# A change to a kernel

A Trainium2 kernel in Tile for eight cores. Each change is traced through the code before it is run; then its result is given, and at the end why.

## The inputs

From the reference program:

~~~python
kernel_name = 'mk_seq_postln_d1_jaxref_r4_5de41b'
~~~

The reference program's inputs, by name, type and shape, before any split over the cores:

~~~text
L0_attn_embedded: bfloat16 [8, 512, 256]
L0_attn_Wq: bfloat16 [256, 256]
L0_attn_bq: bfloat16 [256]
L0_attn_Wk: bfloat16 [256, 256]
L0_attn_bk: bfloat16 [256]
L0_attn_Wv: bfloat16 [256, 256]
L0_attn_bv: bfloat16 [256]
L0_attn_gamma: bfloat16 [256]
L0_attn_beta: bfloat16 [256]
L0_ffn_w1_w: bfloat16 [1024, 256]
L0_ffn_w1_s: bfloat16 [1024]
L0_ffn_w2_w: bfloat16 [1024, 256]
L0_ffn_w2_s: bfloat16 [1024]
L0_ffn_h1_w: bfloat16 [1024, 1024]
L0_ffn_h1_s: bfloat16 [1024]
L0_ffn_h2_w: bfloat16 [1024, 1024]
L0_ffn_h2_s: bfloat16 [1024]
L0_ffn_w3_w: bfloat16 [256, 1024]
L0_ffn_w3_s: bfloat16 [256]
~~~

## The kernel

This version passes the check below.

~~~python
import concourse.bass as bass
from concourse import mybir
from concourse.masks import make_identity
BF = mybir.dt.bfloat16
F32 = mybir.dt.float32
ACT = mybir.ActivationFunctionType
ALU = mybir.AluOpType
AX = mybir.AxisListType
def input_shard_spec():
    return {"L0_attn_embedded": (("core_a", "core_b", "hbm"), None, None)}
def kernel(tc, ins, outs):
    nc = tc.nc
    out = outs[0]
    x_d = ins["L0_attn_embedded"][0]
    SC = 1.0 / float(512.0 ** 0.5)
    EPS = 1e-5
    from contextlib import ExitStack
    with ExitStack() as es:
        cp = es.enter_context(tc.sbuf_pool(name="consts", bufs=1))
        wp = es.enter_context(tc.sbuf_pool(name="weights", bufs=1))
        ap_ = es.enter_context(tc.sbuf_pool(name="acts", bufs=1))
        pp = es.enter_context(tc.sbuf_pool(name="probs", bufs=3))
        tp = es.enter_context(tc.sbuf_pool(name="tmp", bufs=2))
        ps_s = es.enter_context(tc.psum_pool(name="ps_s", bufs=3))
        ps_t = es.enter_context(tc.psum_pool(name="ps_t", bufs=3))
        ps_a = es.enter_context(tc.psum_pool(name="ps_a", bufs=1))
        ps_m = es.enter_context(tc.psum_pool(name="ps_m", bufs=1))
        ET = mybir.EngineType
        es.enter_context(tc.manual_schedule(engines={ET.PE, ET.Activation, ET.DVE, ET.Pool, ET.SP}))
        wqP = wp.tile([128, 2, 16, 32], BF, name="wqP")
        wkP = wp.tile([128, 2, 16, 32], BF, name="wkP")
        wvP = wp.tile([128, 2, 16, 32], BF, name="wvP")
        nc.gpsimd.memset(wqP[:], 0.0)
        nc.vector.memset(wkP[:], 0.0)
        nc.gpsimd.memset(wvP[:], 0.0)
        def wload(name, d, rows, cols):
            t = wp.tile([128, cols // 128, rows], BF, name=name)
            nc.sync.dma_start_transpose(out=t[:], in_=d)
            return t
        xT = wload("xT", x_d, 512, 256)
        wqT = wload("wqT", ins["L0_attn_Wq"][:, :], 256, 256)
        wkT = wload("wkT", ins["L0_attn_Wk"][:, :], 256, 256)
        wvT = wload("wvT", ins["L0_attn_Wv"][:, :], 256, 256)
        w1T = wload("w1T", ins["L0_ffn_w1_w"][:, :], 1024, 256)
        w2T = wload("w2T", ins["L0_ffn_w2_w"][:, :], 1024, 256)
        h1T = wload("h1T", ins["L0_ffn_h1_w"][:, :], 1024, 1024)
        h2T = wload("h2T", ins["L0_ffn_h2_w"][:, :], 1024, 1024)
        w3T = wload("w3T", ins["L0_ffn_w3_w"][:, :], 256, 1024)
        brow = cp.tile([1, 2, 16, 32], BF, name="brow")
        nc.vector.memset(brow[:], 0.0)
        nc.vector.memset(brow[:, 1, :, 16:17], 1.0)
        nc.scalar.dma_start(out=brow[:, 0, :, 0:16], in_=ins["L0_attn_bq"][:].rearrange("(o h d) -> o h d", o=1, d=16))
        nc.scalar.dma_start(out=brow[:, 1, :, 0:16], in_=ins["L0_attn_bk"][:].rearrange("(o h d) -> o h d", o=1, d=16))
        bvb = cp.tile([128, 16, 32], BF, name="bvb")
        nc.gpsimd.memset(bvb[:], 0.0)
        nc.gpsimd.memset(bvb[:, :, 16:17], 1.0)
        nc.scalar.dma_start(
            out=bvb[:, :, 0:16],
            in_=ins["L0_attn_bv"][:].rearrange("(h d) -> h d", d=16).partition_broadcast(128))
        x_sb = ap_.tile([128, 4, 256], BF, name="x_sb")
        nc.gpsimd.dma_start(out=x_sb[:], in_=x_d.rearrange("(t p) c -> p t c", p=128))
        scr = cp.tile([32, 128], BF, name="scr")
        for i, n in enumerate(["w1_s", "w2_s", "h1_s", "h2_s"]):
            nc.gpsimd.dma_start(out=scr[8 * i:8 * i + 8, :], in_=ins["L0_ffn_" + n][:].rearrange("(a b) -> a b", b=128))
        gam = cp.tile([128, 256], BF, name="gam")
        bet = cp.tile([128, 256], BF, name="bet")
        w3s = cp.tile([128, 256], BF, name="w3s")
        nc.gpsimd.dma_start(out=gam[:], in_=ins["L0_attn_gamma"][:].partition_broadcast(128))
        nc.gpsimd.dma_start(out=bet[:], in_=ins["L0_attn_beta"][:].partition_broadcast(128))
        nc.gpsimd.dma_start(out=w3s[:], in_=ins["L0_ffn_w3_s"][:].partition_broadcast(128))
        ident = cp.tile([128, 128], BF, name="ident")
        make_identity(nc, ident[:])
        one1 = cp.tile([1, 1], BF, name="one1")
        nc.vector.memset(one1[:], 1.0)
        mps = [cp.tile([128, 4, 32], BF, name="mpad%d" % i) for i in range(3)]
        for m_ in mps:
            nc.vector.memset(m_[:], 0.0)
        vone = cp.tile([128, 32], BF, name="vone")
        nc.vector.memset(vone[:], 0.0)
        nc.vector.memset(vone[:, 16:17], 1.0)
        mhalf = cp.tile([128, 1], F32, name="mhalf")
        nc.vector.memset(mhalf[:], -0.5)
        def padw(P_, T_, eng):
            o, i = P_[:, :, :, 0:16], T_[:].rearrange("p a (h d) -> p a h d", d=16)
            if eng is nc.scalar:
                eng.copy(o, i)
            else:
                eng.tensor_copy(o, i)
        bps = ps_m.tile([128, 8], F32, name="mm")
        for j in range(2):
            for g in range(4):
                nc.tensor.matmul(bps[:, 4 * j + g:4 * j + g + 1],
                                 brow[:, j, 4 * g:4 * g + 4, :].rearrange("p h d -> p (h d)"), one1[:],
                                 start=True, stop=True)
        bcol = cp.tile([128, 8], F32, name="bcol")
        nc.vector.tensor_copy(bcol[:], bps[:])
        scol = cp.tile([128, 32], F32, name="scol")
        def mk_scol():
            sps = ps_m.tile([128, 32], BF, name="mm")
            nc.tensor.transpose(sps[:], scr[:], ident[0:32, 0:32])
            nc.scalar.copy(scol[:], sps[:])
        qT = ap_.tile([128, 4, 512], BF, name="qT")
        kT = ap_.tile([128, 4, 512], BF, name="kT")
        qA = ap_.tile([128, 4, 512], BF, name="qA")
        vF = ap_.tile([128, 4, 16, 32], BF, name="vF")
        vZ = ap_.tile([128, 4, 16, 32], BF, name="vZ")
        nc.gpsimd.memset(vZ[:], 0.0)
        def proj_qk(dst, wP, j, g, pool, nm, eng):
            p = pool.tile([128, 512], F32, name=nm)
            for a in range(2):
                nc.tensor.matmul(p[:], wP[:, a, 4 * g:4 * g + 4, :].rearrange("p h d -> p (h d)"), xT[:, a, :],
                                 start=(a == 0), stop=(a == 1))
            bias = bcol[:, 4 * j + g:4 * j + g + 1]
            if eng is nc.scalar:
                nc.scalar.activation(dst[:, g, :], p[:], ACT.Identity, bias=bias)
            else:
                nc.vector.tensor_scalar(out=dst[:, g, :], in0=p[:], scalar1=bias, scalar2=None, op0=ALU.add)
        def proj_v(kt):
            p = ps_t.tile([128, 512], F32, name="st")
            for a in range(2):
                nc.tensor.matmul(p[:], xT[:, a, kt * 128:(kt + 1) * 128],
                                 wvP[:, a].rearrange("p h d -> p (h d)"), start=(a == 0), stop=(a == 1))
            nc.vector.tensor_add(vF[:, kt].rearrange("p h d -> p (h d)"), p[:], bvb[:].rearrange("p h d -> p (h d)"))
            nc.gpsimd.tensor_copy(vZ[:, kt, :, 0:16], vF[:, kt, :, 0:16])
        def s_head(u, hh):
            g, qt = divmod(u, 4)
            r = slice(32 * hh, 32 * hh + 32)
            s = ps_s.tile([128, 512], F32, name="s")
            nc.tensor.matmul(s[:], qT[r, g, qt * 128:(qt + 1) * 128], kT[r, g, :], start=True, stop=True)
            nc.vector.tensor_reduce(out=mps[u % 3][:, hh, 16:17], in_=s[:], axis=AX.X, op=ALU.max, negate=True)
        def q_part(u):
            g, qt = divmod(u, 4)
            c = slice(qt * 128, qt * 128 + 128)
            p = ps_m.tile([128, 128], F32, name="mm")
            nc.tensor.matmul(p[:], mps[u % 3][:].rearrange("p h d -> p (h d)"), ident[:], start=True, stop=False)
            nc.tensor.matmul(p[:], ident[:], qT[:, g, c], start=False, stop=True)
            nc.scalar.copy(qA[:, g, c], p[:])
        avs = [None] * 4
        Ps = {}
        def t_head(u, hh):
            g, qt = divmod(u, 4)
            c = slice(qt * 128, qt * 128 + 128)
            if hh == 0:
                Ps[u] = pp.tile([128, 4, 4, 128], BF, name="P")
            r = slice(32 * hh, 32 * hh + 32)
            st = ps_t.tile([128, 4, 128], F32, name="st")
            for kt in range(4):
                nc.tensor.matmul(st[:, kt, :], kT[r, g, kt * 128:(kt + 1) * 128], qA[r, g, c], start=True, stop=True)
            nc.scalar.activation(Ps[u][:, hh], st[:], ACT.Exp, scale=SC)
        Pms = {}
        def mask(u):
            g, qt = divmod(u, 4)
            Pms[u] = pp.tile([128, 4, 128], BF, name="Pm")
            nc.gpsimd.affine_select(out=Pms[u][:], in_=Ps[u][:, :, qt, :], pattern=[[0, 4], [-1, 128]],
                                    compare_op=ALU.is_ge, fill=0.0, base=0, channel_multiplier=1)
        def av_part(u):
            g, qt = divmod(u, 4)
            if qt == 0:
                avs[g] = ps_a.tile([128, 512], F32, name="av")
            av = avs[g]
            c = slice(qt * 128, qt * 128 + 128)
            P, Pm = Ps.pop(u), Pms.pop(u)
            mms = [(kt, "F" if kt > qt else "1", False) for kt in range(4)] + [(qt, "Z", True)]
            for n, (kt, w, masked) in enumerate(mms):
                for hh in range(4):
                    r = slice(32 * hh, 32 * hh + 32)
                    W = vone[:] if w == "1" else (vF if w == "F" else vZ)[:, kt, 4 * g + hh, :]
                    nc.tensor.matmul(av[r, c], W, Pm[:, hh, :] if masked else P[:, hh, kt, :],
                                     start=(n == 0), stop=(n == 4), skip_group_check=True)
        x1 = ap_.tile([128, 4, 256], BF, name="x1")
        x1T = ap_.tile([128, 2, 512], BF, name="x1T")
        xb = ap_.tile([128, 4, 256], F32, name="xb")
        def stats(src):
            st6 = tp.tile([128, 6], F32, name="st6")
            mv = tp.tile([128, 2], F32, name="mv")
            rs = tp.tile([128, 1], F32, name="rs")
            nc.vector.bn_stats(st6[:], src)
            nc.vector.bn_aggr(mv[:], st6[:])
            nc.vector.tensor_scalar(out=rs[:], in0=mv[:, 1:2], scalar1=EPS, scalar2=None, op0=ALU.add)
            nc.gpsimd.tensor_tensor(out=rs[:], in0=rs[:], in1=mhalf[:], op=ALU.pow)
            return mv, rs
        def z_steps(g):
            T = {}
            def e(f):
                return f
            def tr():
                T["zt"] = tp.tile([128, 16, 32], F32, name="zt")
                nc.vector.transpose(out=T["zt"][:], in_=avs[g][:].rearrange("p (t j) -> p j t", j=16))
            def rec():
                T["rd"] = tp.tile([128, 16, 1], F32, name="rd")
                nc.vector.reciprocal(T["rd"][:], T["zt"][:, :, 16:17])
            def mul():
                T["y"] = tp.tile([128, 16, 16], F32, name="y")
                nc.vector.tensor_mul(T["y"][:], T["zt"][:, :, 0:16], T["rd"][:].to_broadcast([128, 16, 16]))
                T["yf"] = T["y"][:].rearrange("p j d -> p (j d)")
            def add():
                (nc.vector if g == 3 else nc.gpsimd).tensor_tensor(out=T["yf"], in0=T["yf"], in1=x_sb[:, g, :], op=ALU.add)
            def mkstats(key):
                def bn():
                    T["st6"] = tp.tile([128, 6], F32, name="st6")
                    nc.vector.bn_stats(T["st6"][:], T[key])
                def agg():
                    T["mv"] = tp.tile([128, 2], F32, name="mv")
                    nc.vector.bn_aggr(T["mv"][:], T["st6"][:])
                def rs():
                    T["rs"] = tp.tile([128, 1], F32, name="rs")
                    nc.vector.tensor_scalar(out=T["rs"][:], in0=T["mv"][:, 1:2], scalar1=EPS, scalar2=None, op0=ALU.add)
                    nc.gpsimd.tensor_tensor(out=T["rs"][:], in0=T["rs"][:], in1=mhalf[:], op=ALU.pow)
                return [bn, agg, rs]
            def n1():
                T["yn"] = tp.tile([128, 256], F32, name="yn")
                T["ynf"] = T["yn"][:]
                nc.vector.scalar_tensor_tensor(out=T["ynf"], in0=T["yf"], scalar=T["mv"][:, 0:1], in1=gam[:],
                                               op0=ALU.subtract, op1=ALU.mult)
            def n2():
                nc.vector.scalar_tensor_tensor(out=T["ynf"], in0=T["ynf"], scalar=T["rs"][:], in1=xb[:, g, :],
                                               op0=ALU.mult, op1=ALU.add)
            def n3():
                nc.vector.tensor_scalar(out=x1[:, g, :], in0=T["ynf"], scalar1=T["mv"][:, 0:1], scalar2=T["rs"][:],
                                        op0=ALU.subtract, op1=ALU.mult)
            def pt():
                T["p"] = ps_m.tile([128, 2, 128], BF, name="mm")
                for a in range(2):
                    nc.tensor.transpose(T["p"][:, a, :], x1[:, g, a * 128:(a + 1) * 128], ident[:])
            def cp_():
                nc.scalar.copy(x1T[:, :, g * 128:(g + 1) * 128], T["p"][:])
            nop = lambda: None
            if g == 3:
                return [tr, rec, mul, add] + mkstats("yf") + [n1, n2] + mkstats("ynf") + [n3, pt, cp_]
            return [tr, rec, mul, add, nop] + mkstats("yf") + [n1, n2] + mkstats("ynf") + [nop, n3, nop, pt, cp_]
        hA = ap_.tile([128, 8, 512], BF, name="hA")
        hB = ap_.tile([128, 8, 512], BF, name="hB")
        mine = ap_.tile([128, 4, 256], BF, name="mine")
        def l1(f, ot):
            tk = slice(f * 256, f * 256 + 256)
            oc = slice(ot * 128, ot * 128 + 128)
            ab = ps_s.tile([128, 2, 256], F32, name="s")
            for w, W in enumerate((w1T, w2T)):
                for a in range(2):
                    nc.tensor.matmul(ab[:, w, :], W[:, a, oc], x1T[:, a, tk], start=(a == 0), stop=(a == 1))
            si = tp.tile([128, 256], F32, name="si")
            nc.scalar.activation(si[:], ab[:, 0, :], ACT.Silu, scale=scol[:, ot:ot + 1])
            nc.vector.scalar_tensor_tensor(out=hA[:, ot, tk], in0=ab[:, 1, :], scalar=scol[:, 8 + ot:9 + ot], in1=si[:],
                                           op0=ALU.mult, op1=ALU.mult)
        def hid(f, src, W, dst, so, o2):
            tk = slice(f * 256, f * 256 + 256)
            p = ps_t.tile([128, 2, 256], F32, name="st")
            for i in range(2):
                ot = 2 * o2 + i
                for k in range(8):
                    nc.tensor.matmul(p[:, i, :], W[:, k, ot * 128:ot * 128 + 128], src[:, k, tk], start=(k == 0), stop=(k == 7))
            for i in range(2):
                ot = 2 * o2 + i
                nc.scalar.activation(dst[:, ot, tk], p[:, i, :], ACT.Gelu, scale=scol[:, so + ot:so + ot + 1])
        def w3(g):
            o = ps_s.tile([128, 256], F32, name="s")
            for k in range(8):
                nc.tensor.matmul(o[:], hA[:, k, g * 128:g * 128 + 128], w3T[:, k, :], start=(k == 0), stop=(k == 7))
            y = tp.tile([128, 256], F32, name="yo")
            nc.vector.tensor_mul(y[:], o[:], w3s[:])
            nc.vector.tensor_add(y[:], y[:], x1[:, g, :])
            mv, rs = stats(y[:])
            nc.vector.tensor_scalar(out=mine[:, g, :], in0=y[:], scalar1=mv[:, 0:1], scalar2=rs[:],
                                    op0=ALU.subtract, op1=ALU.mult)
        padw(wqP, wqT, nc.vector)
        padw(wkP, wkT, nc.scalar)
        proj_qk(qT, wqP, 0, 0, ps_s, "s", nc.scalar)
        proj_qk(kT, wkP, 1, 0, ps_t, "st", nc.vector)
        padw(wvP, wvT, nc.gpsimd)
        for hh in range(4):
            s_head(0, hh)
        proj_qk(qT, wqP, 0, 1, ps_t, "st", nc.scalar)
        for hh in range(4):
            s_head(1, hh)
            if hh == 0:
                q_part(0)
            if hh == 1:
                proj_qk(kT, wkP, 1, 1, ps_t, "st", nc.scalar)
        for kt in range(4):
            proj_v(kt)
        mk_scol()
        later = [[] for _ in range(64 + 32)]
        for i, g in enumerate((2, 3)):
            later[4 + 4 * i].append(lambda g=g: proj_qk(qT, wqP, 0, g, ps_t, "st", nc.scalar))
            later[6 + 4 * i].append(lambda g=g: proj_qk(kT, wkP, 1, g, ps_t, "st", nc.scalar))
        for g in range(4):
            later[12 * g].append(lambda g=g: nc.gpsimd.tensor_tensor(
                out=xb[:, g, :], in0=x_sb[:, g, :], in1=bet[:], op=ALU.add))
        for g in range(4):
            base = 4 * (4 * g + 4) + 3
            for i, f in enumerate(z_steps(g)):
                later[base + i].append(f)
        for u in range(17):
            for h in range(4):
                if u + 2 < 16:
                    s_head(u + 2, (h + 2) % 4)
                if u < 16:
                    t_head(u, h)
                if h == 2 and u > 0:
                    av_part(u - 1)
                if h == 1 and u + 1 < 16:
                    q_part(u + 1)
                if h == 3 and u < 16:
                    mask(u)
                for f in later[4 * u + h]:
                    f()
        fl = [f for l in later[68:] for f in l]
        def nxt():
            if fl:
                fl.pop(0)()
        every = ap_.tile([128, 8, 4, 256], BF, name="every")
        for f in range(2):
            for ot in range(8):
                l1(f, ot)
                nxt()
            for o2 in range(4):
                hid(f, hA, h1T, hB, 16, o2)
                for _ in range(4):
                    nxt()
            for o2 in range(4):
                hid(f, hB, h2T, hA, 24, o2)
            for t in range(2):
                w3(2 * f + t)
            with tc.collective(replica_groups=[list(range(8))], shared_outs=[every[:, :, 2 * f:2 * f + 2, :]], sems=1) as cc:
                (recv,) = cc.sems
                dst = every[:, :, 2 * f:2 * f + 2, :]
                cc.remote_dma_broadcast_einops(dst.rearrange("p r t c -> p r (t c)"),
                                               mine[:, 2 * f:2 * f + 2, :].rearrange("p t c -> p (t c)"),
                                               remote_sem=recv, repeat="R p f -> S p R f")
                cc.wait_inc(recv, 16, acquire=[dst])
            for r in range(8):
                nc.sync.dma_start(out=out[r][256 * f:256 * f + 256, :].rearrange("(t p) c -> p t c", p=128), in_=every[:, r, 2 * f:2 * f + 2, :])
~~~

## The check

Each version is built for the chip and then run in the instruction-level simulator with its race detector on. The run must end, and the outputs must be finite and agree with the reference within bounds. A version can fail by a data race, a semaphore race, a deadlock, NaN or inf, wrong values, a read of memory that it has not written, or a refusal by the build. The simulator fills memory that was never written with NaN and refuses most reads of bytes that still belong to an earlier tile. Tile gives a tile its slot at its first write; tiles of one tag take their slots in the order in which the code first writes them, while other ready work may be reordered; a deadlock over slots is found when the kernel is built. The race detector takes semaphore waits and drains, with what follows from them, as order. Queue order serves between TensorE's matmuls and transposes, except in the row-tile case below; on another engine it does not order a compute instruction's write after an earlier compute instruction's read, whatever the distance. It also counts as data races, when nothing orders them, two engines on one PSUM bank and 32-partition quadrant, reads included; two matmuls from different row tiles of one tiling mode into one bank and quadrant; and two Pool instructions in which different Q7 cores both read or both write the same 16 partitions, the cores being counted from each operand's start partition. A wait on an engine's compute instruction covers its earlier compute instructions. Most reads of SBUF or PSUM bytes last written under another tensor's name are refused, padding included.

## Change 1, to the kernel above

~~~diff
--- before.py
+++ after.py
@@ -22,7 +22,8 @@
         pp = es.enter_context(tc.sbuf_pool(name="probs", bufs=3))
         tp = es.enter_context(tc.sbuf_pool(name="tmp", bufs=2))
         ps_s = es.enter_context(tc.psum_pool(name="ps_s", bufs=3))
-        ps_t = es.enter_context(tc.psum_pool(name="ps_t", bufs=3))
+        ps_t = es.enter_context(tc.psum_pool(name="ps_t", bufs=2))
+        ps_f = es.enter_context(tc.psum_pool(name="ps_f", bufs=1))
         ps_a = es.enter_context(tc.psum_pool(name="ps_a", bufs=1))
         ps_m = es.enter_context(tc.psum_pool(name="ps_m", bufs=1))
         ET = mybir.EngineType
@@ -51,12 +52,12 @@
         nc.vector.memset(brow[:, 1, :, 16:17], 1.0)
         nc.scalar.dma_start(out=brow[:, 0, :, 0:16], in_=ins["L0_attn_bq"][:].rearrange("(o h d) -> o h d", o=1, d=16))
         nc.scalar.dma_start(out=brow[:, 1, :, 0:16], in_=ins["L0_attn_bk"][:].rearrange("(o h d) -> o h d", o=1, d=16))
-        bvb = cp.tile([128, 16, 32], BF, name="bvb")
-        nc.gpsimd.memset(bvb[:], 0.0)
-        nc.gpsimd.memset(bvb[:, :, 16:17], 1.0)
-        nc.scalar.dma_start(
-            out=bvb[:, :, 0:16],
-            in_=ins["L0_attn_bv"][:].rearrange("(h d) -> h d", d=16).partition_broadcast(128))
+        bvr = cp.tile([1, 16, 32], BF, name="bvr")
+        nc.vector.memset(bvr[:], 0.0)
+        nc.vector.memset(bvr[:, :, 16:17], 1.0)
+        nc.scalar.dma_start(out=bvr[:, :, 0:16], in_=ins["L0_attn_bv"][:].rearrange("(o h d) -> o h d", o=1, d=16))
+        or1 = cp.tile([1, 128], BF, name="or1")
+        nc.vector.memset(or1[:], 1.0)
         x_sb = ap_.tile([128, 4, 256], BF, name="x_sb")
         nc.gpsimd.dma_start(out=x_sb[:], in_=x_d.rearrange("(t p) c -> p t c", p=128))
         scr = cp.tile([32, 128], BF, name="scr")
@@ -95,10 +96,14 @@
         bcol = cp.tile([128, 8], F32, name="bcol")
         nc.vector.tensor_copy(bcol[:], bps[:])
         scol = cp.tile([128, 32], F32, name="scol")
+        s1h = cp.tile([128, 8], F32, name="s1h")
+        s12 = cp.tile([128, 8], F32, name="s12")
         def mk_scol():
             sps = ps_m.tile([128, 32], BF, name="mm")
             nc.tensor.transpose(sps[:], scr[:], ident[0:32, 0:32])
-            nc.scalar.copy(scol[:], sps[:])
+            nc.vector.tensor_copy(scol[:], sps[:])
+            nc.vector.tensor_scalar(out=s1h[:], in0=scol[:, 0:8], scalar1=0.5, scalar2=None, op0=ALU.mult)
+            nc.vector.tensor_mul(s12[:], s1h[:], scol[:, 8:16])
         qT = ap_.tile([128, 4, 512], BF, name="qT")
         kT = ap_.tile([128, 4, 512], BF, name="kT")
         qA = ap_.tile([128, 4, 512], BF, name="qA")
@@ -119,8 +124,9 @@
             p = ps_t.tile([128, 512], F32, name="st")
             for a in range(2):
                 nc.tensor.matmul(p[:], xT[:, a, kt * 128:(kt + 1) * 128],
-                                 wvP[:, a].rearrange("p h d -> p (h d)"), start=(a == 0), stop=(a == 1))
-            nc.vector.tensor_add(vF[:, kt].rearrange("p h d -> p (h d)"), p[:], bvb[:].rearrange("p h d -> p (h d)"))
+                                 wvP[:, a].rearrange("p h d -> p (h d)"), start=(a == 0), stop=False)
+            nc.tensor.matmul(p[:], or1[:], bvr[:].rearrange("p h d -> p (h d)"), start=False, stop=True)
+            nc.scalar.copy(vF[:, kt].rearrange("p h d -> p (h d)"), p[:])
             nc.gpsimd.tensor_copy(vZ[:, kt, :, 0:16], vF[:, kt, :, 0:16])
         def s_head(u, hh):
             g, qt = divmod(u, 4)
@@ -180,22 +186,22 @@
             nc.gpsimd.tensor_tensor(out=rs[:], in0=rs[:], in1=mhalf[:], op=ALU.pow)
             return mv, rs
         def z_steps(g):
+            fast = g in (1, 3)
             T = {}
-            def e(f):
-                return f
             def tr():
                 T["zt"] = tp.tile([128, 16, 32], F32, name="zt")
                 nc.vector.transpose(out=T["zt"][:], in_=avs[g][:].rearrange("p (t j) -> p j t", j=16))
             def rec():
                 T["rd"] = tp.tile([128, 16, 1], F32, name="rd")
                 nc.vector.reciprocal(T["rd"][:], T["zt"][:, :, 16:17])
+            eng = nc.vector if fast else nc.gpsimd
             def mul():
                 T["y"] = tp.tile([128, 16, 16], F32, name="y")
-                nc.vector.tensor_mul(T["y"][:], T["zt"][:, :, 0:16], T["rd"][:].to_broadcast([128, 16, 16]))
+                eng.tensor_tensor(out=T["y"][:], in0=T["zt"][:, :, 0:16], in1=T["rd"][:].to_broadcast([128, 16, 16]), op=ALU.mult)
                 T["yf"] = T["y"][:].rearrange("p j d -> p (j d)")
             def add():
-                (nc.vector if g == 3 else nc.gpsimd).tensor_tensor(out=T["yf"], in0=T["yf"], in1=x_sb[:, g, :], op=ALU.add)
-            def mkstats(key):
+                eng.tensor_tensor(out=T["yf"], in0=T["yf"], in1=x_sb[:, g, :], op=ALU.add)
+            def mkstats(key, nm):
                 def bn():
                     T["st6"] = tp.tile([128, 6], F32, name="st6")
                     nc.vector.bn_stats(T["st6"][:], T[key])
@@ -206,42 +212,68 @@
                     T["rs"] = tp.tile([128, 1], F32, name="rs")
                     nc.vector.tensor_scalar(out=T["rs"][:], in0=T["mv"][:, 1:2], scalar1=EPS, scalar2=None, op0=ALU.add)
                     nc.gpsimd.tensor_tensor(out=T["rs"][:], in0=T["rs"][:], in1=mhalf[:], op=ALU.pow)
-                return [bn, agg, rs]
-            def n1():
+                def nmr():
+                    T["nm"] = tp.tile([128, 1], F32, name="nm")
+                    nc.vector.scalar_tensor_tensor(out=T["nm"][:], in0=T["mv"][:, 0:1], scalar=-1.0, in1=T["rs"][:],
+                                                   op0=ALU.mult, op1=ALU.mult)
+                return [bn, agg, rs] + ([nmr] if nm else [])
+            def yn():
                 T["yn"] = tp.tile([128, 256], F32, name="yn")
                 T["ynf"] = T["yn"][:]
+            def n1f():
+                yn()
                 nc.vector.scalar_tensor_tensor(out=T["ynf"], in0=T["yf"], scalar=T["mv"][:, 0:1], in1=gam[:],
                                                op0=ALU.subtract, op1=ALU.mult)
-            def n2():
+            def n2f():
                 nc.vector.scalar_tensor_tensor(out=T["ynf"], in0=T["ynf"], scalar=T["rs"][:], in1=xb[:, g, :],
                                                op0=ALU.mult, op1=ALU.add)
-            def n3():
+            def n3f():
                 nc.vector.tensor_scalar(out=x1[:, g, :], in0=T["ynf"], scalar1=T["mv"][:, 0:1], scalar2=T["rs"][:],
                                         op0=ALU.subtract, op1=ALU.mult)
+            def n1s():
+                yn()
+                nc.scalar.activation(T["ynf"], T["yf"], ACT.Identity, bias=T["nm"][:], scale=T["rs"][:])
+            def n2s():
+                nc.gpsimd.tensor_tensor(out=T["ynf"], in0=T["ynf"], in1=gam[:], op=ALU.mult)
+                nc.gpsimd.tensor_tensor(out=T["ynf"], in0=T["ynf"], in1=xb[:, g, :], op=ALU.add)
+            def n3s():
+                nc.scalar.activation(x1[:, g, :], T["ynf"], ACT.Identity, bias=T["nm"][:], scale=T["rs"][:])
             def pt():
                 T["p"] = ps_m.tile([128, 2, 128], BF, name="mm")
                 for a in range(2):
                     nc.tensor.transpose(T["p"][:, a, :], x1[:, g, a * 128:(a + 1) * 128], ident[:])
             def cp_():
                 nc.scalar.copy(x1T[:, :, g * 128:(g + 1) * 128], T["p"][:])
-            nop = lambda: None
-            if g == 3:
-                return [tr, rec, mul, add] + mkstats("yf") + [n1, n2] + mkstats("ynf") + [n3, pt, cp_]
-            return [tr, rec, mul, add, nop] + mkstats("yf") + [n1, n2] + mkstats("ynf") + [nop, n3, nop, pt, cp_]
+            def nop():
+                pass
+            if fast:
+                return [tr, rec, mul, add] + mkstats("yf", False) + [n1f, n2f] + mkstats("ynf", False) + [n3f, pt, cp_]
+            return ([tr, rec, mul, add, nop, nop] + mkstats("yf", True) + [nop, n1s, n2s, nop, nop]
+                    + mkstats("ynf", True) + [nop, n3s, nop, pt, cp_])
         hA = ap_.tile([128, 8, 512], BF, name="hA")
         hB = ap_.tile([128, 8, 512], BF, name="hB")
         mine = ap_.tile([128, 4, 256], BF, name="mine")
-        def l1(f, ot):
+        def l1(f, ot, pool, nm):
             tk = slice(f * 256, f * 256 + 256)
             oc = slice(ot * 128, ot * 128 + 128)
-            ab = ps_s.tile([128, 2, 256], F32, name="s")
-            for w, W in enumerate((w1T, w2T)):
-                for a in range(2):
-                    nc.tensor.matmul(ab[:, w, :], W[:, a, oc], x1T[:, a, tk], start=(a == 0), stop=(a == 1))
-            si = tp.tile([128, 256], F32, name="si")
-            nc.scalar.activation(si[:], ab[:, 0, :], ACT.Silu, scale=scol[:, ot:ot + 1])
-            nc.vector.scalar_tensor_tensor(out=hA[:, ot, tk], in0=ab[:, 1, :], scalar=scol[:, 8 + ot:9 + ot], in1=si[:],
-                                           op0=ALU.mult, op1=ALU.mult)
+            T = {}
+            def mm():
+                T["ab"] = pool.tile([128, 2, 256], F32, name=nm)
+                for w, W in enumerate((w1T, w2T)):
+                    for a in range(2):
+                        nc.tensor.matmul(T["ab"][:, w, :], W[:, a, oc], x1T[:, a, tk], start=(a == 0), stop=(a == 1))
+            def act():
+                T["t"] = tp.tile([128, 256], F32, name="si", bufs=3)
+                nc.scalar.activation(T["t"][:], T["ab"][:, 0, :], ACT.Tanh, scale=s1h[:, ot:ot + 1])
+                T["b"] = tp.tile([128, 256], BF, name="sb", bufs=3)
+                nc.scalar.activation(T["b"][:], T["ab"][:, 1, :], ACT.Copy, scale=s12[:, ot:ot + 1])
+            def dve():
+                T["u"] = tp.tile([128, 256], BF, name="su", bufs=3)
+                nc.vector.scalar_tensor_tensor(out=T["u"][:], in0=T["t"][:], scalar=1.0, in1=T["ab"][:, 0, :],
+                                               op0=ALU.add, op1=ALU.mult)
+            def pool_():
+                nc.gpsimd.tensor_tensor(out=hA[:, ot, tk], in0=T["u"][:], in1=T["b"][:], op=ALU.mult)
+            return [mm, act, dve, pool_]
         def hid(f, src, W, dst, so, o2):
             tk = slice(f * 256, f * 256 + 256)
             p = ps_t.tile([128, 2, 256], F32, name="st")
@@ -252,16 +284,39 @@
             for i in range(2):
                 ot = 2 * o2 + i
                 nc.scalar.activation(dst[:, ot, tk], p[:, i, :], ACT.Gelu, scale=scol[:, so + ot:so + ot + 1])
-        def w3(g):
-            o = ps_s.tile([128, 256], F32, name="s")
-            for k in range(8):
-                nc.tensor.matmul(o[:], hA[:, k, g * 128:g * 128 + 128], w3T[:, k, :], start=(k == 0), stop=(k == 7))
-            y = tp.tile([128, 256], F32, name="yo")
-            nc.vector.tensor_mul(y[:], o[:], w3s[:])
-            nc.vector.tensor_add(y[:], y[:], x1[:, g, :])
-            mv, rs = stats(y[:])
-            nc.vector.tensor_scalar(out=mine[:, g, :], in0=y[:], scalar1=mv[:, 0:1], scalar2=rs[:],
-                                    op0=ALU.subtract, op1=ALU.mult)
+        w3S = wp.tile([128, 8, 256], BF, name="w3S")
+        def w3_mm(o, g, ks):
+            if ks[0] == 0:
+                nc.tensor.matmul(o[:], ident[:], x1[:, g, :], start=True, stop=False)
+            for k in ks:
+                nc.tensor.matmul(o[:], hA[:, k, g * 128:g * 128 + 128], w3S[:, k, :], start=False, stop=(k == 7))
+        def w3_fin(os_, gs):
+            st6 = [tp.tile([128, 6], F32, name="st6") for _ in gs]
+            mv = [tp.tile([128, 2], F32, name="mv") for _ in gs]
+            rs = [tp.tile([128, 1], F32, name="rs") for _ in gs]
+            R = range(len(gs))
+            for i in R:
+                nc.vector.bn_stats(st6[i][:], os_[i][:])
+            for i in R:
+                nc.vector.bn_aggr(mv[i][:], st6[i][:])
+            for i in R:
+                nc.vector.tensor_scalar(out=rs[i][:], in0=mv[i][:, 1:2], scalar1=EPS, scalar2=None, op0=ALU.add)
+            for i in R:
+                nc.gpsimd.tensor_tensor(out=rs[i][:], in0=rs[i][:], in1=mhalf[:], op=ALU.pow)
+            for i in R:
+                nc.vector.tensor_scalar(out=mine[:, gs[i], :], in0=os_[i][:], scalar1=mv[i][:, 0:1], scalar2=rs[i][:],
+                                        op0=ALU.subtract, op1=ALU.mult)
+        every = ap_.tile([128, 8, 4, 256], BF, name="every")
+        def send(g0, n):
+            dst = every[:, :, g0:g0 + n, :]
+            with tc.collective(replica_groups=[list(range(8))], shared_outs=[dst], sems=1) as cc:
+                (recv,) = cc.sems
+                cc.remote_dma_broadcast_einops(dst.rearrange("p r t c -> p r (t c)"),
+                                               mine[:, g0:g0 + n, :].rearrange("p t c -> p (t c)"),
+                                               remote_sem=recv, repeat="R p f -> S p R f")
+                cc.wait_inc(recv, 16, acquire=[dst])
+            for g in range(g0, g0 + n):
+                nc.sync.dma_start(out=out[:, 128 * g:128 * g + 128, :].rearrange("r p c -> p r c"), in_=every[:, :, g, :])
         padw(wqP, wqT, nc.vector)
         padw(wkP, wkT, nc.scalar)
         proj_qk(qT, wqP, 0, 0, ps_s, "s", nc.scalar)
@@ -286,10 +341,23 @@
         for g in range(4):
             later[12 * g].append(lambda g=g: nc.gpsimd.tensor_tensor(
                 out=xb[:, g, :], in0=x_sb[:, g, :], in1=bet[:], op=ALU.add))
+        for k2 in range(4):
+            later[16 + 6 * k2].append(lambda k2=k2: nc.gpsimd.tensor_tensor(
+                out=w3S[:, 2 * k2:2 * k2 + 2, :], in0=w3T[:, 2 * k2:2 * k2 + 2, :],
+                in1=w3s[:].rearrange("p (o c) -> p o c", o=1).to_broadcast([128, 2, 256]), op=ALU.mult))
+        zend = 0
         for g in range(4):
             base = 4 * (4 * g + 4) + 3
-            for i, f in enumerate(z_steps(g)):
+            st = z_steps(g)
+            if (base + len(st) - 2) % 4 == 0:
+                st.insert(-2, lambda: None)
+            for i, f in enumerate(st):
                 later[base + i].append(f)
+            if g == 1:
+                zend = base + i
+        for ot in range(8):
+            for i, f in enumerate(l1(0, ot, ps_f, "f")):
+                later[zend + 2 + 3 * ot + i].append(f)
         for u in range(17):
             for h in range(4):
                 if u + 2 < 16:
@@ -304,29 +372,36 @@
                     mask(u)
                 for f in later[4 * u + h]:
                     f()
-        fl = [f for l in later[68:] for f in l]
-        def nxt():
-            if fl:
-                fl.pop(0)()
-        every = ap_.tile([128, 8, 4, 256], BF, name="every")
-        for f in range(2):
-            for ot in range(8):
-                l1(f, ot)
-                nxt()
-            for o2 in range(4):
-                hid(f, hA, h1T, hB, 16, o2)
-                for _ in range(4):
-                    nxt()
-            for o2 in range(4):
-                hid(f, hB, h2T, hA, 24, o2)
-            for t in range(2):
-                w3(2 * f + t)
-            with tc.collective(replica_groups=[list(range(8))], shared_outs=[every[:, :, 2 * f:2 * f + 2, :]], sems=1) as cc:
-                (recv,) = cc.sems
-                dst = every[:, :, 2 * f:2 * f + 2, :]
-                cc.remote_dma_broadcast_einops(dst.rearrange("p r t c -> p r (t c)"),
-                                               mine[:, 2 * f:2 * f + 2, :].rearrange("p t c -> p (t c)"),
-                                               remote_sem=recv, repeat="R p f -> S p R f")
-                cc.wait_inc(recv, 16, acquire=[dst])
-            for r in range(8):
-                nc.sync.dma_start(out=out[r][256 * f:256 * f + 256, :].rearrange("(t p) c -> p t c", p=128), in_=every[:, r, 2 * f:2 * f + 2, :])
+        for l in later[68:]:
+            for f in l:
+                f()
+        def l1b(o2):
+            A, B = l1(1, 2 * o2, ps_s, "s"), l1(1, 2 * o2 + 1, ps_s, "s")
+            for a, b in zip(A, B):
+                a()
+                b()
+        for o2 in range(4):
+            hid(0, hA, h1T, hB, 16, o2)
+        l1b(0)
+        for o2 in range(4):
+            hid(0, hB, h2T, hA, 24, o2)
+            if o2 < 3:
+                l1b(o2 + 1)
+        hid(1, hA, h1T, hB, 16, 0)
+        oA = [ps_s.tile([128, 256], F32, name="s") for _ in range(2)]
+        for t in range(2):
+            w3_mm(oA[t], t, range(8))
+        w3_fin(oA, [0, 1])
+        send(0, 2)
+        for o2 in range(1, 4):
+            hid(1, hA, h1T, hB, 16, o2)
+        for o2 in range(4):
+            hid(1, hB, h2T, hA, 24, o2)
+        oB = [ps_s.tile([128, 256], F32, name="s") for _ in range(2)]
+        for t in range(2):
+            w3_mm(oB[t], 2 + t, range(6))
+        for t in range(2):
+            w3_mm(oB[t], 2 + t, range(6, 8))
+        w3_fin(oB, [2, 3])
+        send(2, 1)
+        send(3, 1)
~~~

### Trace

**Step 1, the hunks.**
- Pools: `ps_t` goes from 3 to 2 buffers and a new `ps_f` has 1.
- `bvb` [128,16,32] is replaced by a row `bvr` [1,16,32] and a row `or1` [1,128].
- `mk_scol` evacuates on VectorE and derives `s1h` and `s12`.
- `proj_v` adds a K=1 bias matmul and evacuates on ScalarE.
- `z_steps`: groups 0 and 2 take a Pool/ScalarE path with a new tag `nm`; groups 1 and 3 stay on VectorE.
- `l1` becomes four closures, Tanh in place of Silu, with tags `si`, `sb`, `su` at 3 buffers.
- `w3` becomes `w3_mm` and `w3_fin`, with `w3S` = `w3T`*`w3s` made on Pool.
- `send` replaces the inline collective; it is called three times.
- `later` gains the `w3S` steps, an inserted no-op and `l1(0, ...)`. The tail is reordered.

**Step 2, PSUM space.** Each tile is one bank or less: 3 + 2 + 1 + 1 + 1 = 8 banks, exactly the eight available. In SBUF, `w3S` adds 4 KiB per partition and the small tags about 3 KiB. Weights come to about 59 KiB, acts to 64, probs to 15, tmp to about 14, far below 208.

**Step 3, does `ps_t` with two slots wedge?** Every "st" user (`proj_qk`, `proj_v`, `t_head`, `hid`) emits its evacuation right after its matmuls, before the next "st" is written. No third live tile is needed.

**Step 4, `proj_v`.** The group is a=0 with `start=True`, a=1 with neither flag, then `matmul(p[:], or1[:], bvr...)` with `stop=True`. Shapes are [1,128] and [1,512] into [128,512], one bank. `or1` is all ones and `bvr` is zero except the biases and column 16 = 1. The `wvP` columns 16..31 are zero from the memset, so `vF[..., 16]` = 1, as `bvb` gave. Do the different K sizes form a row-tile conflict? The K=1 matmul sits at row tile 0 and the others fill the array. No two different row tiles of one mode write the bank, so queue order serves. The later reuse of that bank by `t_head` row tiles 32..96 comes after the ScalarE evacuation.

**Step 5, `ps_m` with one slot.** The danger is `q_part` falling between `pt` and `cp_`: its matmul would wait for a ScalarE copy queued behind its own. `q_part` runs at h=1, before `later` of that slot. Slow list length: 6+4+5+4+5 = 24. For g=0 base is 19, `pt` at 41, `cp_` at 42. Slot 41 is 1 mod 4, so `q_part(11)` precedes `pt` and the next one is at 45. Fast length: 4+3+2+3+3 = 15, and (35+13) % 4 = 0, so a no-op goes in at -2. Then `pt` is at 49 and `cp_` at 50, while `q_part` is at 49 (before) and 53. For g=2, `pt` is at 73, and for g=3 at 81, where no `q_part` remains. The line `if (base + len(st) - 2) % 4 == 0` closes this.

**Step 6, `ps_a`.** `tr` for g is at slot 16g+19; the next group's first `av_part` is at 4(4g+5)+2 = 16g+22. The read is emitted before the overwrite.

**Step 7, tmp tags with two buffers.** Take g=2 against g=3. g=2 has its second `mv` at 67, `rs` at 68, `nmr` at 69, `n3s` at 71. g=3 has `mv` at 72 and 77, `rs` at 73 and 78. The `mv` of 72 takes the slot of g=2's first, last read at 60; the `mv` of 77 takes the one last read at 69. `rs` at 73 follows `n1s` at 62, and 78 follows 71. `y` for g=3 is written at 69, when the `y` of g=1 is long finished. `yn` for g=2 (62) and for g=3 (74) fit two slots. No cycle arises. The g=0/g=1 pair repeats the same offsets.

**Step 8, `l1(0)` in the loop.** `zend` = 50, so ot=0 runs at 52..55, ot=3 at 61..64, ot=7 at 73..76, within 96 entries. `ps_f` has one slot: `dve` of ot is at 54+3ot and `mm` of ot+1 at 55+3ot, so the last read is emitted first. `x1T[:, :, 0:256]` is written by `cp_` at 42 and 50, before slot 52. `s1h` and `s12` are written in `mk_scol` before the loop.

**Step 9, the formula.** silu(x) = 0.5x(1+tanh(x/2)) with x = s1*a. `t` = tanh(0.5*s1*a), `u` = (t+1)*a, `b` = 0.5*s1*s2*c. The product `u`*`b` is silu(s1 a)*s2 c. The bf16 intermediates are as coarse as `hA` itself.

**Step 10, a PSUM collision inside `act`/`dve`?** ScalarE's Copy of `ab[:, 1, :]` and VectorE's read of `ab[:, 0, :]` share a bank, and the data edge through `t` covers only the Tanh. Tile, however, serializes any same-bank pair of two engines within a tensor, so `dve` also waits for the Copy. `pool_` reads only `u` and `b` in SBUF, so Pool never touches PSUM. `dve` has only one PSUM input.

**Step 11, operands.** ACTIVATE takes scale and bias as [128,1] pointers, which covers `n1s`, `n3s` and the Copy's pointer scale. The Pool `mul` reads `zt` and the broadcast `rd`, both SBUF. All Pool operands in the new lines start at partition 0, so each core keeps its own partitions.

**Step 12, the slow path's algebra.** `nm` = -mean*rs; `n1s` gives (y-mean)*rs; `n2s` multiplies by `gam` and adds `xb`, emitted at 0 and 24 for these groups, before 31 and 63. This equals the old result.

**Step 13, the tail.** `hid(0, hA, ...)` reads columns 0..255 after all eight `pool_` steps were drained from `later[68:]`. `l1b(0)`..`l1b(3)` write columns 256..511 and the last is called at o2=2, before `hid(1, hA, h1T, hB, 16, 0)`. Each `l1b` holds two of three "s" slots, and `dve` frees them before the next pair depends on them. `oA` and `oB` hold two each. `w3_mm` starts with identity times `x1`, then k=0..7 with `stop` at 7; `oB` splits 0..5 and 6..7 across two different banks. `w3S` pieces are written at 16, 22, 28, 34. Both `bn_stats` and `tensor_scalar` read PSUM on VectorE only.

**Step 14, `send`.** Slices 0:2, 2:3 and 3:4 of `every` and `mine` are disjoint and cover 0..3. Each call opens its own collective with `sems=1` and waits 16 with `acquire=[dst]`; the output DMA then reads `every[:, :, g, :]`. Both sides are [128,8,256], and rows 128g..128g+127 match the old placement. Does the shorter payload change 16? The two old calls waited 16 with 1024 bytes per partition; the printed lines tie the count to no size. How a third collective gets its semaphore lies inside the builder, unseen.

**Step 15, weighing.** No fault is found. The riskiest new access is VectorE's read of `T["ab"][:, 0, :]` beside ScalarE's Copy in the same bank, closed by Tile's same-bank serialization; slot reuse in `ps_m` is closed by the inserted no-op. Some doubt remains over the third collective. The forecast is that the version should pass.

Verdict before the run: it passes the check (chance of passing: 82 in 100).

### Result

The version passed the check.

## Why change 1 passed

A near version deadlocked:

~~~text
concourse.bass_interp.DeadlockException: Deadlock detected!
Tile mm_1140 (needed by I-1141, InstMatmult from kernel.py::141) is waiting for a slot of tag 'mm' (without tag= or offset=, a tile's tag is its name) of pool 'ps_m' (bufs=1); all of that tag's slots are held by mm_1128.
If the tiles on a line above must be live at the same time, raise bufs= for their tag or give some of them another tag.
Core 0, ins I-1142, InstMatmult from kernel.py::142 deadlocked waiting for instruction I-1141, InstMatmult from kernel.py::141 to start in instruction I-1142
[cut]
~~~

From that version to this one:

~~~diff
--- before.py
+++ after.py
@@ -349,5 +349,8 @@
         for g in range(4):
             base = 4 * (4 * g + 4) + 3
-            for i, f in enumerate(z_steps(g)):
+            st = z_steps(g)
+            if (base + len(st) - 2) % 4 == 0:
+                st.insert(-2, lambda: None)
+            for i, f in enumerate(st):
                 later[base + i].append(f)
             if g == 1:
~~~

The weak spot is pool `ps_m`, `bufs=1`: its tag `mm` serves both `q_part` and the transposes in `pt`, and `manual_schedule` lists PE and Activation. If `pt` comes in slot 4u and `cp_` in slot 4u+1, `q_part(u+1)` is emitted between them, because the loop calls `q_part` before `later[4 * u + h]`. Its matmul then needs the slot that `pt` holds. `cp_`, which frees that slot, stands on ScalarE behind the `nc.scalar.copy(qA...)` that needs the matmul: a cycle.

For g=1 the base is 35 and the list has 15 steps, so `pt` would fall at 48 and `cp_` at 49, where `q_part(13)` runs first. 48 % 4 is 0, so `st.insert(-2, lambda: None)` moves them to 49 and 50: `q_part(13)` comes before `pt`, and the next call is at 53.

The near version lacks exactly that test. Its message shows a matmul waiting for `mm` of `ps_m` (bufs=1), held by mm_1128. Counted in the changed file, lines 141 and 142 are the two matmuls of `q_part`, and in the near version only `q_part(13)` is emitted between a `pt` and its `cp_`; so the waiter is `q_part(13)` and the holder g=1's `pt`. g=3 would have had `pt` at 80, harmless, since the last `q_part` is at 57. The deciding rule, one slot freed only after its reader, comes from the message and the code.

On a chip. No chip run of this version is shown, and a pass in the simulator leaves that open.

The trace in hindsight. The forecast was right. Step 5 decided it: it names the cycle, and its 24, 15, 41, 49, 73 and 81 recount correctly. Step 15 nevertheless ranked the `ab` bank first, ahead of `ps_m`.

Step 1 is false where it says "groups 1 and 3 stay on VectorE": the old line `(nc.vector if g == 3 else nc.gpsimd)` put group 1's `add` on Pool, so it moves. Step 13 is false in "all eight `pool_` steps were drained from `later[68:]`": those of ot=0 to 4 fall at 55 to 67 and run in the loop, and only the three at 70, 73 and 76 are drained; all eight still precede `hid(0, hA, ...)`. Step 14 is false in "waits 16": the call itself executes nothing; later accesses to `dst`, here the output DMA's reads, wait for the count.

Step 14's two doubts are settled. Here the `repeat=` push adds 2 per sender, 16 in all, whatever the payload, and the third collective passed. No step checks that `w3_fin` keeps two `st6`, `mv` and `rs` tiles live, which two buffers just hold.

To carry over. When work is rescheduled around a one-buffer PSUM tag under a manual schedule, list the slot of each write and of its freeing read, and check that no other user of the tag is emitted between them with its own evacuation ahead on the same engine.
